# A change to a kernel

A Trainium2 kernel in raw Bass. Each change is traced through the code before it is run; then its result is given, and at the end why.

## The inputs

From the reference program:

~~~python
kernel_name = 'mk_decoder_preln_d4_seqx_r8_e74a7a'
~~~

The reference program's inputs, by name, type and shape:

~~~text
x: float32 [4, 512, 128]
ctx_1024: float32 [4, 32, 128]
mask_BxSxS2_bk0: bool [4, 512, 32]
mask_SxS2_ik1: int32 [512, 32]
L0_attn_ln1_g: float32 [128]
L0_attn_ln1_b: float32 [128]
L0_attn_wq: float32 [128, 128]
L0_attn_wk: float32 [128, 128]
L0_attn_wv: float32 [128, 128]
L0_attn_wo: float32 [128, 128]
L0_attn_ln2_g: float32 [128]
L0_attn_ln2_b: float32 [128]
L0_attn_w1: float32 [128, 512]
L0_attn_w2: float32 [512, 128]
L0_xattn_Wq: float32 [128, 128]
L0_xattn_Wkv: float32 [128, 256]
L0_xattn_Wproj: float32 [128, 128]
L0_xattn_bproj: float32 [128]
L0_ffn_gate_w: float32 [128, 8]
L0_ffn_gate_b: float32 [8]
L0_ffn_w1: float32 [8, 128, 1024]
L0_ffn_b1: float32 [8, 1024]
L0_ffn_w2: float32 [8, 512, 128]
L0_ffn_b2: float32 [8, 128]
L1_attn_rms_weight: float32 [128]
L1_attn_w_A: float32 [128, 128]
L1_attn_b_A: float32 [128]
L1_attn_w_x: float32 [128, 128]
L1_attn_w_sidegate: float32 [128, 128]
L1_attn_w_output: float32 [128, 128]
L1_attn_w_o: float32 [128, 128]
L1_xattn_Wq: float32 [128, 128]
L1_xattn_Wk: float32 [128, 128]
L1_xattn_Wv: float32 [128, 128]
L1_ffn_norm1_w: float32 [128]
L1_ffn_w1: float32 [512, 128]
L1_ffn_act_scale: float32 [1]
L1_ffn_act_bias: float32 [1]
L1_ffn_norm2_w: float32 [512]
L1_ffn_w2: float32 [128, 512]
L2_attn_qkv_w: float32 [3072, 128]
L2_attn_z_w: float32 [1024, 128]
L2_attn_b_w: float32 [8, 128]
L2_attn_a_w: float32 [8, 128]
L2_attn_conv_w: float32 [3072, 1, 4]
L2_attn_dt_bias: float32 [8]
L2_attn_A_log: float32 [8]
L2_attn_norm_w: float32 [128]
L2_attn_out_w: float32 [128, 1024]
L2_xattn_Wq: float32 [128, 128]
L2_xattn_bq: float32 [128]
L2_xattn_Wk: float32 [128, 128]
L2_xattn_bk: float32 [128]
L2_xattn_Wv: float32 [128, 128]
L2_xattn_bv: float32 [128]
L2_xattn_Wo: float32 [128, 128]
L2_xattn_bo: float32 [128]
L2_ffn_gate_w: float32 [64, 128]
L2_ffn_w_gate: float32 [64, 96, 128]
L2_ffn_w_up: float32 [64, 96, 128]
L2_ffn_w_down: float32 [64, 128, 96]
L3_attn_Wq: float32 [128, 128]
L3_attn_bq: float32 [128]
L3_attn_Wk: float32 [128, 128]
L3_attn_bk: float32 [128]
L3_attn_Wv: float32 [128, 128]
L3_attn_bv: float32 [128]
L3_attn_Wo: float32 [128, 128]
L3_attn_bo: float32 [128]
L3_attn_gamma: float32 [128]
L3_attn_beta: float32 [128]
L3_xattn_Wq: float32 [128, 128]
L3_xattn_bq: float32 [128]
L3_xattn_Wk: float32 [128, 128]
L3_xattn_bk: float32 [128]
L3_xattn_Wv: float32 [128, 128]
L3_xattn_bv: float32 [128]
L3_xattn_Wo: float32 [128, 128]
L3_xattn_bo: float32 [128]
L3_ffn_Wm: float32 [1536, 128]
L3_ffn_Wp: float32 [128, 1536]
L3_ffn_Wc1: float32 [32, 128]
L3_ffn_Wc2: float32 [1536, 32]
~~~

## The kernel

This version passes the check below. Parts that the changes do not touch are left out, as marked.

~~~python
from contextlib import ExitStack, contextmanager
import numpy as np
import concourse.bass as bass
from concourse import mybir
ALU = mybir.AluOpType
ACT = mybir.ActivationFunctionType
AX = mybir.AxisListType
F32 = mybir.dt.float32
F32R = mybir.dt.float32r
BF16 = mybir.dt.bfloat16
I32 = mybir.dt.int32
B, S, D, M = 4, 512, 128, 32
T = B * S
P = 128
NT, TB = T // P, S // P
H, HD = 16, 8
# ... lines 17 to 27 left out
def after(eng, sem, n):
    if n > 0:
        eng.wait_ge(sem, n)
# ... lines 31 to 37 left out
def sl(i, n=S):
    return slice(i * n, (i + 1) * n)
def norm(nc, k, src, dst, eps, inner=None, scaled=None, onto=None):
    with ExitStack() as mem, stage(nc, "centred squared var ln inv used ratio ln2 inv2 chain") as (block, s):
        sb = lambda n, w: mem.enter_context(nc.sbuf_tensor(f"{n}_{nc.next_id()}", [P, w], F32))
# ... lines 43 to 106 left out
        sb = lambda n, w: mem.enter_context(nc.sbuf_tensor(f"{n}_{nc.next_id()}", [P, w], F32))
# ... lines 108 to 184 left out
def l0_lookup_mlp(nc, k, h, y, x):
    C = 4
    with ExitStack() as mem, stage(nc, "up rounded grid act down chain done") as (block, s):
        sb = lambda n, w: mem.enter_context(nc.sbuf_tensor(f"{n}_{nc.next_id()}", [P, w], F32))
# ... lines 189 to 191 left out
        def _(pe):
            def down(i):
# ... lines 194 to 197 left out
                nc.tensor.matmul(k.ps[4 + b % 2][:, :], w2[:, sl(c, P)], g[:, sl(i % 3)], start=c == 0, stop=c == C - 1).then_inc(s["down"], 1)
            for i in range(B * C):
                after(pe, s["grid"], i - 3)
                nc.tensor.matmul(k.ps[i % 4][:, :], w1[:, sl(i % C, P)], h[:, sl(i // C)], start=True, stop=True).then_inc(s["up"], 1)
# ... lines 202 to 244 left out
def cross_attention(nc, k, xn, x, q, pre, names, scale, biased, mask=None, fill=0.0, spare=False):
# ... lines 246 to 248 left out
    with ExitStack() as mem:
        sb = lambda n, w, p=P: mem.enter_context(nc.sbuf_tensor(f"{n}_{nc.next_id()}", [p, w], F32))
# ... lines 251 to 253 left out
        with stage(nc, "repeated rows added spread") as (block, s):
            @block.vector
            def _(dve):
# ... lines 257 to 259 left out
                for b in range(B):
                    nc.vector.tensor_tensor(kbig[:, sl(b)].rearrange("p (h m) -> p h m", h=H),
                                            kt[:, sl(b, M)].unsqueeze(1).broadcast_to([P, H, M]),
                                            k.w["head_cols"].unsqueeze(2).broadcast_to([P, H, M]), ALU.mult).then_inc(s["spread"], 1)
                for b in range(B):
# ... lines 265 to 270 left out
                    nc.vector.tensor_tensor(vbig[:, sl(b)].rearrange("p (c e) -> p c e", c=4),
                                            v.unsqueeze(1).broadcast_to([P, 4, P]),
                                            k.w["head_rows"].rearrange("p (c e) -> p c e", c=4), ALU.mult).then_inc(s["spread"], 1)
                dve.wait_ge(s["spread"], 2 * B)
# ... lines 275 to 283 left out
        sems = "scores max_ready centred weights turned copied sums values log inv normed proj done chain"
        with stage(nc, sems) as (block, s):
            turned = k.ps[2:4]
            @block.tensor
            def _(pe):
# ... lines 289 to 308 left out
                def turn(i):
                    pe.wait_ge(s["weights"], i + 1)
# ... lines 311 to 316 left out
                    mm.then_inc(s["turned"], 1)
# ... lines 318 to 329 left out
            def _(dve):
# ... lines 331 to 343 left out
                for i in range(NT + 2 * TB):
# ... lines 345 to 352 left out
                    mx = rmax[:, sl(i, H)]
                    dve.wait_ge(s["scores"], i + 1)
                    after(dve, s["weights"], i - 1)
# ... lines 356 to 361 left out
                    link(nc.vector.tensor_reduce(mx, heads(sc), AX.X, ALU.max))
                    if spare:
                        link(nc.vector.tensor_scalar(mx, mx, 0.0, None, ALU.max))
                        nc.vector.tensor_scalar(d[:, (i % 2) * E + S:(i % 2 + 1) * E], mx, -1.0, None, ALU.mult)
                    nc.vector.tensor_tensor(heads(dd), heads(sc), mx.unsqueeze(2).broadcast_to([P, H, M]), ALU.subtract).then_inc(s["centred"], 1)
            @block.scalar
            def _(act):
                nc.scalar.preload_act_table_set(LN_EXP)
                def copy(i):
                    b, t = divmod(i, TB)
                    act.wait_ge(s["turned"], i + 1)
                    after(act, s["values"], b - 1)
                    dst = pt[:, (b % 2) * 4 * S:(b % 2 + 1) * 4 * S].rearrange("p (c t) -> p c t", c=4)[:, :, sl(t, P)]
                    ins = nc.scalar.activation(dst, turned[i % 2][:, :].rearrange("p (c t) -> p c t", c=4), ACT.Copy)
# ... lines 376 to 384 left out
                for i in range(NT + TB):
                    if i < NT:
                        w = S + (H if spare else 0)
                        act.wait_ge(s["centred"], i + 1)
                        after(act, s["turned"], i - 1)
                        nc.scalar.activation(p[:, (i % 2) * E:(i % 2) * E + w], d[:, (i % 2) * E:(i % 2) * E + w], ACT.Exp).then_inc(s["weights"], 1)
                    if 1 <= i <= NT:
                        copy(i - 1)
                    if i > TB and i % TB == 3:
                        invert(i // TB - 1)
def load_big(nc, k, name):
    with nc.Block() as block:
        @block.sync
        def _(sp):
            sp.dma_start(k.big[:, 0:k.ap[name].shape[1]], k.ap[name]).then_inc(k.big_loaded, 16)
def layer1(nc, k, x, y, a):
    norm(nc, k, x, y, 1e-5)
    cross_attention(nc, k, y, x, a, "L0_xattn_", ("Wq", "Wk", "Wv", "Wproj"), HD ** -0.5, False,
                    mask=k.mask0[:, :], fill=-1e30, spare=True)
def layer7(nc, k, x, y, a):
    norm(nc, k, x, y, 1e-5)
    cross_attention(nc, k, y, x, a, "L2_xattn_", ("Wq", "Wk", "Wv", "Wo"), HD ** -0.5, True,
                    mask=k.mask2[:, :], fill=-10000.0)
def layer10(nc, k, x, y, a):
# ... lines 409 to 421 stand in the diff
def three(nc, out, w_, data, cur, start, stop):
    (dh, dl), (ph, pl) = data, w_
    nc.tensor.matmul(out, pl, dh[:, cur], start=start, stop=False)
# ... lines 425 to 431 stand in the diff
    names = ("y_high y_low w_high w_low gate up silu h high low down weighted done logits shifted exps routed turned stored chain rep_0 rep_1 rep_2")
    table = nc.dram_tensor(f"routing_{nc.next_id()}", (G, T), F32).ap()
    with ExitStack() as mem, stage(nc, names) as (block, s):
# ... lines 435 to 444 stand in the diff
        gate_bias = lambda j: k.w["L0_ffn_b1"][:, j // C * 2 * C + C + j % C:][:, 0:1]
        up_bias = lambda j: k.w["L0_ffn_b1"][:, j // C * 2 * C + j % C:][:, 0:1]
        groups = N // PER
        @block.sync
        def _(sp):
            sp.wait_ge(s["turned"], 1)
            for tb in range(4):
                for odd in range(2):
                    src = wt[32 * tb + NT * odd:32 * tb + NT * (odd + 1), :].rearrange("p (e t) -> p e t", e=4)
                    dst = table.rearrange("(e o) (i u t) -> o u i e t", o=2, i=NT, u=4)[odd, tb]
                    sp.dma_start(dst, src).then_inc(s["stored"], 16)
            sp.wait_ge(s["stored"], 128)
            for q in range(groups):
                pair, e = divmod(q, G)
                after(sp, s["weighted"], 2 * (q - R + 1))
                tokens = slice(2 * pair * S, 2 * (pair + 1) * S)
# ... lines 461 to 467 stand in the diff
                mm = nc.tensor.matmul(k.ps[6][:, sl(i, G)], y[:, sl(i, P)], k.w["L0_ffn_gate_w"], start=True, stop=True)
            mm.then_inc(s["logits"], 1)
            for n in range(N + LAG):
                if n < N:
                    pe.wait_ge(s["w_low"], n // 2 + 1)
                    pe.wait_ge(s["y_low"], units[n][2] + 1)
                    after(pe, s["silu"], n - 1)
                    three(nc, gate_bank(n), (part(wh, n, 0), part(wl, n, 0)), (yh, yl), sl(n % 2), True, True).then_inc(s["gate"], 1)
                    after(pe, s["h"], n - 1)
                    three(nc, up_bank(n), (part(wh, n, 1), part(wl, n, 1)), (yh, yl), sl(n % 2), True, True).then_inc(s["up"], 1)
                m = n - LAG
                if m >= 0:
                    q, j = m // PER, units[m][1]
                    pe.wait_ge(s["low"], m + 1)
                    if j % C == 0:
                        after(pe, s["weighted"], 2 * (q - 2) + m % 2 + 1)
                        if q == 1:
                            pe.wait_ge(s["shifted"], 1)
                    three(nc, sums(q, m % 2), (part(wh, m, 2), part(wl, m, 2)), (hh, hl), sl(m % 3), j % C == 0, j % C == C - 1).then_inc(s["down"], 1)
        @block.scalar
        def _(act):
            def high(b):
                after(act, s["up"], 2 * J + b - 3 if b >= 2 else 0)
                nc.scalar.activation(yh[:, sl(b % 2)], y[:, sl(b)], ACT.Copy).then_inc(s["y_high"], 1)
            high(0)
            high(1)
            act.wait_ge(s["shifted"], 1)
            nc.scalar.activation(d[:, :], d[:, :], ACT.Exp).then_inc(s["exps"], 1)
            for n in range(N + 1):
                if n < N:
                    act.wait_ge(s["gate"], n + 1)
                    after(act, s["h"], n - 1)
                    nc.scalar.activation(sg[:, sl(n % 2)], gate_bank(n), ACT.Silu, bias=gate_bias(units[n][1])).then_inc(s["silu"], 1)
                if n == 2 * J - 1:
                    high(2)
                    high(3)
                if n:
                    act.wait_ge(s["h"], n)
                    after(act, s["down"], n - 3)
                    nc.scalar.activation(hh[:, sl((n - 1) % 3)], h[:, sl((n - 1) % 2)], ACT.Copy).then_inc(s["high"], 1)
        @block.vector
        def _(dve):
            link = Chain(dve, s["chain"])
            tile = lambda m: m.rearrange("p (t i) -> p t i", i=G)
            pair4 = lambda m: m.rearrange("p (t i j) -> p t i j", i=G, j=G)
            full = [P, NT, G, G]
            this = tile(lg[:, :]).unsqueeze(3).broadcast_to(full)
            other = tile(lg[:, :]).unsqueeze(2).broadcast_to(full)
            before = k.w["before8"].rearrange("p (i j) -> p i j", j=G).unsqueeze(1).broadcast_to(full)
            def low(b):
                dve.wait_ge(s["y_high"], b + 1)
                after(dve, s["up"], 2 * J + b - 3 if b >= 2 else 0)
                nc.vector.tensor_tensor(yl[:, sl(b % 2)], y[:, sl(b)], yh[:, sl(b % 2)].bitcast(F32), ALU.subtract).then_inc(s["y_low"], 1)
            def route(n):
                if n == 0:
                    link(nc.vector.tensor_tensor(pair4(gt), other, this, ALU.is_gt))
                elif n == 2:
                    link(nc.vector.tensor_tensor(pair4(eq), other, this, ALU.is_equal))
                elif n == 4:
                    link(nc.vector.tensor_tensor(pair4(eq), pair4(eq), before, ALU.mult))
                elif n == 6:
                    link(nc.vector.tensor_tensor(gt, gt, eq, ALU.add))
                elif n == 8:
                    link(nc.vector.tensor_reduce(rank[:, :], gt.rearrange("p (a j) -> p a j", j=G), AX.X, ALU.add))
                elif n == 9:
                    dve.wait_ge(s["exps"], 1)
                    link(nc.vector.scalar_tensor_tensor(out=d[:, :], in0=rank[:, :], scalar=2.0, in1=d[:, :], op0=ALU.is_lt, op1=ALU.mult))
                    link(nc.vector.tensor_reduce(tot[:, :], tile(d[:, :]), AX.X, ALU.add))
                elif n == 10:
                    link(nc.vector.reciprocal(tot[:, :], tot[:, :]))
                    link(nc.vector.tensor_tensor(w[:, :].rearrange("p (i t) -> p t i", i=G), tile(d[:, :]), tot[:, :].unsqueeze(2).broadcast_to([P, NT, G]), ALU.mult))
                elif n == 11:
                    nc.vector.transpose(wt[:, :], w[:, :]).then_inc(s["turned"], 1)
            def weigh(q, half):
                n = PER * (q + 1) - 2 + half
                dve.wait_ge(s["down"], n + 1)
                dve.wait_ge(s[f"rep_{q % R}"], 16 * (q // R + 1))
# ... lines 545 to 547 left out
            def add(q, half):
                b = units[PER * q + half][2]
                dve.wait_ge(s["weighted"], 2 * q + half + 1)
# ... lines 551 to 556 left out
            nc.vector.tensor_tensor(tile(d[:, :]), tile(lg[:, :]), mx[:, :].unsqueeze(2).broadcast_to([P, NT, G]), ALU.subtract).then_inc(s["shifted"], 1)
            for n in range(N + 18):
                if n < N:
# ... lines 560 to 563 left out
                    dve.wait_ge(s["silu"], n + 1)
                    dve.wait_ge(s["up"], n + 1)
                    after(dve, s["low"], n - 1)
                    nc.vector.scalar_tensor_tensor(out=h[:, cur], in0=up_bank(n), scalar=up_bias(units[n][1]), in1=sg[:, cur], op0=ALU.add, op1=ALU.mult).then_inc(s["h"], 1)
                if 1 <= n <= N:
                    m = n - 1
                    dve.wait_ge(s["high"], m + 1)
                    after(dve, s["down"], m - 2)
                    nc.vector.tensor_tensor(hl[:, sl(m % 3)], h[:, sl(m % 2)], hh[:, sl(m % 3)].bitcast(F32), ALU.subtract).then_inc(s["low"], 1)
                route(n)
                for q in range(groups):
                    step = n - PER * q - (FIRST_WEIGHED if q == 0 else 14)
# ... lines 576 to 578 left out
def layer3(nc, k, x, y, a):
    norm(nc, k, x, y, 1e-5, inner=(1e-5, k.w["L1_attn_rms_weight"], None, a))
    with ExitStack() as mem, stage(nc, "forget value side gate sig driven scanned gated proj done chain") as (block, s):
        sb = lambda n, w_: mem.enter_context(nc.sbuf_tensor(f"{n}_{nc.next_id()}", [P, w_], F32))
# ... lines 583 to 596 left out
        def _(act):
            for b in range(B):
                after(act, s["gated"], b - 1)
                for j, (sem, dst, bias) in enumerate(((s["forget"], fg, k.w["L1_attn_b_A"]), (s["side"], sd, 0.0), (s["gate"], gt, 0.0))):
                    act.wait_ge(sem, b + 1)
                    nc.scalar.activation(dst[:, sl(b % 2)], k.ps[j][:, :], ACT.Sigmoid, bias=bias).then_inc(s["sig"], 1)
# ... lines 603 to 621 left out
def layer4(nc, k, x, y, a):
    norm(nc, k, x, y, 1e-5)
    q = a
    with ExitStack() as mem:
        sb = lambda n, w_, p=P: mem.enter_context(nc.sbuf_tensor(f"{n}_{nc.next_id()}", [p, w_], F32))
        kt, v, p, pt, mx = sb("kt", B * M), sb("v", B * D, M), sb("p", NT * M), sb("pt", T, M), sb("mx", NT)
        project(nc, k, [(k.w["L1_xattn_Wk"], k.ctx, B * M, kt, None, 1.0), (k.w["L1_xattn_Wq"], y, T, q, None, D ** -0.5)])
        with stage(nc, "scores values centred exps weights turned copied out done chain vcopied") as (block, s):
# ... lines 630 to 657 left out
            def _(dve):
                link = Chain(dve, s["chain"])
                tile = lambda t: t[:, :].rearrange("p (t m) -> p t m", m=M)
                wide = mx[:, :].unsqueeze(2).broadcast_to([P, NT, M])
# ... lines 662 to 667 left out
                nc.vector.tensor_tensor(tile(p), tile(p), wide, ALU.mult).then_inc(s["weights"], 1)
# ... lines 669 to 671 left out
def layer5(nc, k, x, y, a):
    F, C = 512, 4
    norm(nc, k, x, y, 1e-5, inner=(1e-8, k.w["L1_ffn_norm1_w"], None, a))
    w1, w2 = k.w["L1_ffn_w1"], k.w["L1_ffn_w2"]
    with ExitStack() as mem:
        sb = lambda n, w_, dt=F32: mem.enter_context(nc.sbuf_tensor(f"{n}_{nc.next_id()}", [P, w_], dt))
        q1w, q2w, tmp = sb("q1w", F, BF16), sb("q2w", F, BF16), sb("tmp", F)
        part, wmean, wscale = sb("part", 2), sb("wmean", 2), sb("wscale", 2)
        with stage(nc, "abs summed total rounded chain") as (block, s):
            @block.scalar
            def _(act):
                for j, w in enumerate((w1, w2)):
                    after(act, s["abs"], j)
                    nc.scalar.activation(tmp[:, :], w, ACT.Abs, accum_out=part[:, j:j + 1]).then_inc(s["abs"], 1)
            @block.tensor
            def _(pe):
                pe.wait_ge(s["abs"], 2)
                nc.tensor.matmul(k.ps[0][:, 0:2], k.ones, part[:, :], start=True, stop=True).then_inc(s["total"], 1)
# ... lines 690 to 709 left out
        with stage(nc, names) as (block, s):
            col = lambda t, j, i: t[:, j * NT + i:j * NT + i + 1]
            four = lambda t, j, b: t[:, j * NT + b * TB:j * NT + (b + 1) * TB]
            wide = lambda t, j, b: four(t, j, b).unsqueeze(2).broadcast_to([P, TB, P])
            @block.tensor
            def _(pe):
                def turn(i):
# ... lines 717 to 719 left out
                    mm.then_inc(s["turned"], 1)
                turn(0)
                for i in range(B + 2):
                    if i < B:
# ... lines 724 to 729 left out
                        for t in range(TB):
                            n = i * TB + t
                            after(pe, s["relu"], n - 1)
                            nc.tensor.matmul(p_h[n % 2][:, :], q1t[:, (i % 2) * S + t * P:][:, 0:P], q1w[:, :], start=True, stop=True).then_inc(s["up"], 1)
                        if i < B - 1:
                            turn(i + 1)
                    if i >= 2:
                        pe.wait_ge(s["scaled"], i - 1)
# ... lines 738 to 741 left out
                    if 1 <= i <= B:
# ... lines 743 to 757 left out
                        mm.then_inc(s["down"], 1)
            @block.vector
            def _(dve):
# ... lines 761 to 767 left out
                def output(c):
                    dve.wait_ge(s["down"], c + 1)
                    nc.vector.tensor_tensor(tiles(o[:, :]), tiles(p_o[:, :]), wide(un, 1, c), ALU.mult).then_inc(s["scaled"], 1)
                    dve.wait_ge(s["back"], c + 1)
                    nc.vector.tensor_tensor(x[:, sl(c)], x[:, sl(c)], p_back[:, :], ALU.add).then_inc(s["added"], 1)
                for i in range(B + 2):
# ... lines 774 to 777 left out
                    if i < B:
                        dve.wait_ge(s["turned"], i + 1)
# ... lines 780 to 784 left out
                        nc.vector.tensor_scalar(q1[:, sl(i % 2)], f1[:, :], MAGIC + 127.0, MAGIC, ALU.min, ALU.subtract).then_inc(s["quant1"], 1)
# ... lines 786 to 803 left out
            def _(act):
                nc.scalar.preload_act_table_set(LN_EXP)
                def copy_turned(c):
                    for half in range(2):
                        act.wait_ge(s["q2_turned"], 2 * c + half + 1)
                        after(act, s["down"], c)
                        nc.scalar.activation(q2t[:, half * 2 * F:(half + 1) * 2 * F], p_q2[half][:, :].bitcast(BF16), ACT.Copy).then_inc(s["q2_copied"], 1)
                for i in range(B + 1):
                    if i < B:
                        act.wait_ge(s["q_turned"], i + 1)
                        after(act, s["up"], (i - 1) * TB)
                        nc.scalar.activation(q1t[:, sl(i % 2)], p_q, ACT.Copy).then_inc(s["q_copied"], 1)
                        after(act, s["hidden"], i - 1)
                        for t in range(TB):
                            n = i * TB + t
                            act.wait_ge(s["up"], n + 1)
# ... lines 820 to 835 left out
                        cur = sl(i, TB)
                        nc.scalar.activation(ss[:, cur], ss[:, cur], ACT.Ln, scale=1.0 / F, bias=k.eps[1e-8]).then_inc(s["log"], 1)
                        act.wait_ge(s["log"], i + 1)
                        nc.scalar.activation(r1[:, cur], ss[:, cur], ACT.Exp, scale=-0.5).then_inc(s["inv"], 1)
def layer8(nc, k, x, y, a):
    G, F, PAIRS, R, LAG = 64, 96, B // 2, 3, 3
    J, HALF = G * F // P, NT // 2
    norm(nc, k, x, y, 1e-5)
    rows_of = lambda j: [(e, max(j * P, e * F) - j * P, min((j + 1) * P, (e + 1) * F) - j * P)
                         for e in range(G) if e * F < (j + 1) * P and (e + 1) * F > j * P]
    units = [(pair, j, b) for pair in range(PAIRS) for j in range(J) for b in (2 * pair, 2 * pair + 1)]
    N = len(units)
    names = ("y_high y_low w_high w_low gate up silu even odd h high low down done logits shifted exps turned stored chain rep_0 rep_1 rep_2")
    table = nc.dram_tensor(f"routing_{nc.next_id()}", (G, T), F32).ap()
    with ExitStack() as mem, stage(nc, names) as (block, s):
        sb = lambda n, w_, dt=F32: mem.enter_context(nc.sbuf_tensor(f"{n}_{nc.next_id()}", [P, w_], dt))
        rep, yh, yl = sb("rep", 2 * R * S), sb("yh", 2 * S, F32R), sb("yl", 2 * S, F32R)
# ... lines 853 to 883 stand in the diff
                dst = rep[:, q % R * 2 * S:][:, 0:2 * S]
                for e, lo, hi in rows_of(j):
                    sp.dma_start(dst[lo:hi, :], table[e:e + 1, tokens].broadcast_to([hi - lo, 2 * S])).then_inc(s[f"rep_{q % R}"], 16)
        @block.gpsimd
        def _(pool):
            def split(m):
                j = m % J
                src = k.big[:, 0:3 * J * P].rearrange("p (w j e) -> p w j e", w=3, j=J)[:, :, j, :]
                high, low = (t[:, (m % 3) * 3 * P:][:, 0:3 * P].rearrange("p (w e) -> p w e", w=3) for t in (wh, wl))
                after(pool, s["down"], 2 * m - 4)
                nc.gpsimd.tensor_copy(high, src).then_inc(s["w_high"], 1)
                pool.wait_ge(s["w_high"], m + 1)
                nc.gpsimd.tensor_tensor(low, src, high.bitcast(F32), ALU.subtract).then_inc(s["w_low"], 1)
            pool.wait_ge(k.big_loaded, 32)
            split(0)
            split(1)
            for m in range(N // 2):
                n = 2 * m + 1
                pool.wait_ge(s["silu"], n + 1)
                pool.wait_ge(s[f"rep_{m % R}"], last[m])
                nc.gpsimd.tensor_tensor(spread_(m), spread_(m), spread(n), ALU.mult).then_inc(s["odd"], 1)
                if m + 2 < N // 2:
                    split(m + 2)
        @block.tensor
        def _(pe):
            for pair in range(PAIRS):
                for i in range(HALF):
                    mm = nc.tensor.matmul(k.ps[6 + pair][:, sl(i, G)], y[:, sl(pair * HALF + i, P)], k.w["L2_ffn_gate_w"], start=True, stop=True)
                mm.then_inc(s["logits"], 1)
            for n in range(N + LAG):
                if n < N:
# ... lines 915 to 918 left out
                    if n >= 3 and n % 2:
                        pe.wait_ge(s["even"], (n - 3) // 2 + 1)
                    elif n >= 3:
                        pe.wait_ge(s["silu"], n - 2)
                    three(nc, gate_bank(n), (part(wh, n, 0), part(wl, n, 0)), (yh, yl), sl(n % 2), True, True).then_inc(s["gate"], 1)
                    after(pe, s["low"], n - 2)
                    three(nc, up_bank(n), (part(wh, n, 1), part(wl, n, 1)), (yh, yl), sl(n % 2), True, True).then_inc(s["up"], 1)
                m = n - LAG
                if m >= 0:
                    pair, j, b = units[m]
                    pe.wait_ge(s["low"], m + 1)
                    if j == 0:
                        after(pe, s["done"], 2 * pair)
                    three(nc, sums(b), (part(wh, m, 2), part(wl, m, 2)), (hh, hl), sl(m % 3), j == 0, j == J - 1).then_inc(s["down"], 1)
        @block.scalar
        def _(act):
            def high(b):
                after(act, s["up"], 2 * J + b - 3 if b >= 2 else 0)
# ... lines 937 to 945 stand in the diff
                    after(act, s["h"], n - 3)
                    out = spread_(n // 2) if n % 2 else gate_bank(n)
                    nc.scalar.activation(out, gate_bank(n), ACT.Silu).then_inc(s["silu"], 1)
                if n == 2 * J - 1:
                    high(2)
                    high(3)
                if n:
                    act.wait_ge(s["h"], n)
                    after(act, s["down"], n - 3)
                    nc.scalar.activation(hh[:, sl((n - 1) % 3)], up_bank(n - 1), ACT.Copy).then_inc(s["high"], 1)
        @block.vector
        def _(dve):
            link = Chain(dve, s["chain"])
            tile = lambda t: t.rearrange("p (t i) -> p t i", i=G)
            wide = mx[:, 0:HALF].unsqueeze(2).broadcast_to([P, HALF, G])
            def low(b):
                dve.wait_ge(s["y_high"], b + 1)
                nc.vector.tensor_tensor(yl[:, sl(b % 2)], y[:, sl(b)], yh[:, sl(b % 2)].bitcast(F32), ALU.subtract).then_inc(s["y_low"], 1)
            def shift(pair):
                most = mx[:, pair * HALF:(pair + 1) * HALF]
                logits = tile(k.ps[6 + pair])
                dve.wait_ge(s["logits"], pair + 1)
                link(nc.vector.tensor_reduce(most, logits, AX.X, ALU.max))
                nc.vector.tensor_tensor(tile(sc[:, sl(pair)]), logits, most.unsqueeze(2).broadcast_to([P, HALF, G]), ALU.subtract).then_inc(s["shifted"], 1)
            def route(pair, step):
                mine = sc[:, sl(pair)]
                if step == 0:
# ... lines 973 to 1038 stand in the diff
    norm(nc, k, x, y, 1e-5)
    with ExitStack() as mem:
        sb = lambda n, w_, dt=F32: mem.enter_context(nc.sbuf_tensor(f"{n}_{nc.next_id()}", [P, w_], dt))
        g, beta, nbeta, gam, ngam, rest, tot = (sb(n, NT * HH) for n in ("g", "beta", "nbeta", "gam", "ngam", "rest", "tot"))
        delta_gates(nc, k, y, g, beta, nbeta, gam, ngam, rest, tot, HH)
        W = HH * P
        free = k.big[:, 24 * S:36 * S]
        bufs = {n: sb(n, W)[:, :] for n in ("nn", "us", "left")}
        for n in ("at", "vv", "kt"):
            bufs[n] = [sb(n, W)[:, :] for _ in range(2)]
        for n in ("nt", "t", "tt", "yy"):
            bufs[n] = sb(n, HH * 32)[:, :]
        bufs["low"] = bufs["y7"] = sb("low", HH * 64)[:, :]
        bufs["ea"] = [a[:, 0:W], a[:, W:2 * W]]
        bufs["state"] = free[:, 0:4 * W]
        bufs["ex"], bufs["qs"] = free[:, 4 * W:5 * W], [free[:, 5 * W:6 * W], k.spare[:, 0:W]]
        bufs["z"] = sb("z", W)[:, :]
        bufs["tapped"] = [k.mask0[:, 0:256], k.mask0[:, 256:512], k.spare[:, W:W + 256]]
        bufs["ss"], bufs["rstd"] = sb("ss", HH)[:, :], sb("rstd", HH)[:, :]
        delta_rule(nc, k, x, y, bufs, g, beta, nbeta, gam, ngam, rest, tot, HH)
    load_big(nc, k, "big2")
def delta_gates(nc, k, y, g, beta, nbeta, gam, ngam, rest, tot, HH):
    W = NT * HH
    with ExitStack() as mem, stage(nc, "ba shifted exps lns bexp aexp g_ready sums decays chain") as (block, s):
        sb = lambda n, w_: mem.enter_context(nc.sbuf_tensor(f"{n}_{nc.next_id()}", [P, w_], F32))
# ... lines 1064 to 1074 left out
        def _(act):
# ... lines 1076 to 1083 left out
            for j, dst in enumerate((gam, rest, tot)):
                nc.scalar.activation(dst[:, :], k.ps[1][:, sl(j, P)], ACT.Exp).then_inc(s["decays"], 1)
        @block.vector
        def _(dve):
# ... lines 1088 to 1090 left out
            wide = lambda c: c.unsqueeze(1).broadcast_to([P, NT, HH])
# ... lines 1092 to 1108 left out
def delta_rule(nc, k, x, y, bufs, g, beta, nbeta, gam, ngam, rest, tot, HH):
# ... lines 1110 to 1115 left out
    table = (two(DECAY, -2, -1) + two(LOGS, 0, 1) + two(EXP, 1, 2) + two(KEEP, 2, 3) + two(KK, 2, 3) + two(EA, 3, 4) + two(SCALE, 4, 5)
# ... lines 1117 to 1125 left out
    with stage(nc, names) as (block, s):
        nn, nt, t, tt, yy, low, y7, state, us, ex, left, z, ss_, rstd_ = (bufs[n] for n in (
# ... lines 1128 to 1138 left out
        wide = lambda m: m.unsqueeze(1).broadcast_to([P, GH, P])
# ... lines 1140 to 1145 left out
        pairs = UNITS // 2
# ... lines 1147 to 1167 left out
        def _(sp):
            for n in range(2 * UNITS):
                sp.wait_ge(s["z_out"], n + 1)
                sp.dma_start(zs[sl(n // 2, P), sl(n % 2)], zbuf(n)).then_inc(s["z_stored"], 16)
            sp.wait_ge(s["z_stored"], 16 * 2 * UNITS)
            for u in range(UNITS):
                after(sp, s["gated"], 2 * u)
                sp.dma_start(z, zs[sl(u, P), :]).then_inc(s["z_loaded"], 16)
        @block.gpsimd
        def _(pool):
            def whole(i):
                c = clip(i, 1)
                pool.wait_ge(s["scaled"], i + 1)
# ... lines 1181 to 1184 left out
            nc.gpsimd.memset(low, 0.0).then_inc(s["zeroed"], 1)
# ... lines 1186 to 1189 left out
            for slot, u, phase, n in steps():
# ... lines 1191 to 1193 left out
                elif phase == DECAY:
                    after(pool, s["at"], nth(u - 1, n))
                    nc.gpsimd.tensor_tensor(heads4(ex[:, sl(n)]), wide(k.w["after"]), each(g, u, n), ALU.mult).then_inc(s["gs"], 1)
# ... lines 1197 to 1201 left out
                elif phase == SCALE:
                    pool.wait_ge(s["ea_raw"], nth(u, n))
                    pool.wait_ge(s["kept"], nth(u, 1))
                    half = heads4(ea[u][:, sl(n)])
# ... lines 1206 to 1236 left out
        def _(pe):
# ... lines 1238 to 1256 left out
            for slot, u, phase, n in steps():
# ... lines 1258 to 1319 left out
                elif phase == RISE6:
                    pe.wait_ge(s["t_new"], merge(u, 3))
                    for h in range(HH):
                        for j in (0, 2):
                            rows, down = sl(j, C32), sl(j + 1, C32)
                            mm = small(bank(3)[down, sl(h, C32)], ea[u][rows, h * P + down.start:h * P + down.stop], t[rows, sl(h, C32)], j * C32, (j + 1) * C32)
                    mm.then_inc(s["y"], 1)
                elif phase == MERGE6:
                    pe.wait_ge(s["y_copied"], rise(u, 4))
                    pe.wait_ge(s["tt_new"], merge(u, 3))
                    for h in range(HH):
                        cols = sl(h, C32)
                        for j in (1, 3):
                            rows, up = sl(j, C32), sl(j - 1, C32)
# ... lines 1334 to 1566 left out
def causal_attention(nc, k, y, a):
    GROUPS, UNITS, KEEP, LAG = 4, 16, 4, 3
# ... lines 1569 to 1574 left out
    with ExitStack() as mem, stage(nc, names) as (block, s):
        sb = lambda n, w, dt=F32: mem.enter_context(nc.sbuf_tensor(f"{n}_{nc.next_id()}", [P, w], dt))
        qj = [k.big[:, sl(b, 4 * S)] for b in range(B)]
        kd = [k.big[:, 16 * S + b * S:][:, 0:S] for b in range(B)]
        mx = [k.big[:, 20 * S + b * S:][:, 0:S] for b in range(B)]
# ... lines 1580 to 1582 left out
        part, qbias, later4 = sb("part", TB * 3 * H), sb("qbias", 4), sb("later4", S, BF16)
# ... lines 1584 to 1586 left out
        def _(pool):
# ... lines 1588 to 1594 left out
            def spread(b):
                pool.wait_ge(s["v_out"], b + 1)
                after(pool, s["summed"], UNITS * (b - 1))
                for odd in range(2):
                    dst = vj[b % 2][:, :].rearrange("p (n e) -> p n e", e=64)[:, :, 40 * odd:40 * odd + 8]
                    src = a[:, sl(b)].rearrange("p (n e) -> p n e", e=16)[:, :, 8 * odd:8 * odd + 8]
                    ins = nc.gpsimd.tensor_copy(dst, src)
                ins.then_inc(s["v_spread"], 1)
# ... lines 1603 to 1710 left out
        def _(act):
# ... lines 1712 to 1725 left out
            for u in range(B * UNITS):
                w = (TB - u % TB) * P
                for p in range(2):
# ... lines 1729 to 1732 left out
                    src = both(n).rearrange("p (g q) -> p g q", g=2)[:, :, 0:w]
                    dst = pt[u % KEEP][:, sl(p, 2 * S)].rearrange("p (g q) -> p g q", g=2)[:, :, 0:w]
                    nc.scalar.activation(dst, src, ACT.Exp, scale=-1.0).then_inc(s["weights"], 1)
        @block.vector
        def _(dve):
# ... lines 1738 to 1741 left out
            def most(b, n):
                i, kind, key, w, js, gp = looks[n]
                at = b * LOOKS + n
                src = both(at).rearrange("p (g j w) -> p g j w", g=2, w=w)
                first = (i * 3 + kind) * H + gp * 8 + js[1]
                dst = part[:, first:first + 8].rearrange("p (g j) -> p g j", g=2)[:, :, 0:len(js)] if js[1] == 0 else \
# ... lines 1748 to 1754 left out
            def shift(b):
                dve.wait_ge(s["m_turned"], b + 1)
                for j in range(GROUPS):
                    nc.vector.scalar_tensor_tensor(out=qj[b][:, sl(j)], in0=k.ps[7], scalar=spare[:, j:j + 1], in1=qj[b][:, sl(j)],
                                                   op0=ALU.mult, op1=ALU.subtract).then_inc(s["q_shifted"], 1)
# ... lines 1760 to 1780 left out
            for u in range(B * UNITS + 10):
                b, m = divmod(u, UNITS)
                v = u - LAG
                if v >= 0 and v % 8 == 7 and v < B * UNITS:
                    half = v // 8
# ... lines 1786 to 1801 left out
def layer11(nc, k, x, y, a):
    F, R, K, CAND, ROUNDS = 1536, 32, 512, 32, 6
    C = F // P
# ... lines 1805 to 1807 left out
    with ExitStack() as mem:
        sb = lambda n, w_, dt=F32, p=P: mem.enter_context(nc.sbuf_tensor(f"{n}_{nc.next_id()}", [p, w_], dt))
# ... lines 1810 to 1824 left out
        def map_pe(pe, s, blocks):
            N = B * blocks
            def down(n):
# ... lines 1828 to 1831 left out
                nc.tensor.matmul(k.ps[4 + b % 2][:, :], wp[:, sl(c, P)], h[:, sl(n % 2)], start=c == 0, stop=c == blocks - 1).then_inc(s["down"], 1)
            for n in range(N):
                after(pe, s["act"], n - 3)
                nc.tensor.matmul(k.ps[n % 4][:, :], wm[:, sl(n % blocks, P)], y[:, sl(n // blocks)], start=True, stop=True).then_inc(s["up"], 1)
# ... lines 1836 to 1962 left out
def program(nc, ap, out, cols, first, last):
    with ExitStack() as mem:
        sb = lambda n, w, dt=F32, p=P: mem.enter_context(nc.sbuf_tensor(n, [p, w], dt))
        k = Kit()
        k.w = {}
        stored = nc.alloc_semaphore("stored")
# ... lines 1969 to 2031 left out
def more_parts(parts, f, vec, kblocks, rows):
# ... lines 2033 to 2064 left out
    up = np.concatenate([wo[16:], wo[:16]])
# ... lines 2066 to 2084 left out
def more_arrays(arrays, f, kblocks):
    at = np.arange(32)
    low = [(at[:, None] >> (n + 1) == at[None] >> (n + 1)) & (at[:, None] >> n & 1 == 1) & (at[None] >> n & 1 == 0) for n in range(5)]
# ... lines 2088 to 2091 left out
    wide = w1.shape[2] // 2
# ... lines 2093 to 2141 left out
~~~

## The check

Each version is built for the chip and then run in the instruction-level simulator with its race detector on. The run must end, and the outputs must be finite and agree with the reference within bounds. A version can fail by a data race, a semaphore race, a deadlock, NaN or inf, wrong values, a read of memory that it has not written, or a refusal by the build. The simulator fills memory that was never written with NaN and refuses most reads of bytes that still belong to an earlier tile.

## Change 1, to the kernel above

~~~diff
--- before.py
+++ after.py
@@ -409,13 +409,13 @@
     load_big(nc, k, "big3")
     norm(nc, k, x, y, 1e-5)
     cross_attention(nc, k, y, x, a, "L3_xattn_", ("Wq", "Wk", "Wv", "Wo"), HD ** -0.5, True)
-def split_weights(nc, k, pool, s, wh, wl, J, pairs, loaded):
+def split_weights(nc, k, pool, s, wh, wl, J, pairs, loaded, slots):
     pool.wait_ge(k.big_loaded, loaded)
     for m in range(pairs * J):
         j = m % J
         src = k.big[:, 0:3 * J * P].rearrange("p (w j e) -> p w j e", w=3, j=J)[:, :, j, :]
-        high, low = (t[:, (m % 3) * 3 * P:][:, 0:3 * P].rearrange("p (w e) -> p w e", w=3) for t in (wh, wl))
-        after(pool, s["down"], 2 * m - 4)
+        high, low = (t[:, (m % slots) * 3 * P:][:, 0:3 * P].rearrange("p (w e) -> p w e", w=3) for t in (wh, wl))
+        after(pool, s["down"], 2 * (m - slots + 1))
         nc.gpsimd.tensor_copy(high, src).then_inc(s["w_high"], 1)
         pool.wait_ge(s["w_high"], m + 1)
         nc.gpsimd.tensor_tensor(low, src, high.bitcast(F32), ALU.subtract).then_inc(s["w_low"], 1)
@@ -425,7 +425,7 @@
     nc.tensor.matmul(out, ph, dl[:, cur], start=False, stop=False)
     return nc.tensor.matmul(out, ph, dh[:, cur], start=False, stop=stop)
 def layer2(nc, k, x, y, a):
-    G, C, J, PAIRS, R, LAG, FIRST_WEIGHED = 8, 4, 32, B // 2, 3, 3, 18
+    G, C, J, PAIRS, R, LAG, FIRST_WEIGHED, WS = 8, 4, 32, B // 2, 3, 3, 18, 4
     norm(nc, k, x, y, 1e-5)
     units = [(pair, j, b) for pair in range(PAIRS) for j in range(J) for b in (2 * pair, 2 * pair + 1)]
     N, PER = len(units), 2 * C
@@ -435,10 +435,10 @@
         sb = lambda n, w_, dt=F32: mem.enter_context(nc.sbuf_tensor(f"{n}_{nc.next_id()}", [P, w_], dt))
         rep, yh, yl = sb("rep", 2 * R * S), sb("yh", 2 * S, F32R), sb("yl", 2 * S, F32R)
         sg, h, hh, hl = a[:, 0:2 * S], a[:, 2 * S:4 * S], sb("hh", 3 * S, F32R), sb("hl", 3 * S, F32R)
-        wh, wl = sb("wh", 3 * 3 * P, F32R), sb("wl", 3 * 3 * P, F32R)
+        wh, wl = sb("wh", WS * 3 * P, F32R), sb("wl", WS * 3 * P, F32R)
         lg, d, rank, w, wt, mx, tot = (sb(n, c) for n, c in (("lg", NT * G), ("d", NT * G), ("rank", NT * G), ("w", G * NT), ("wt", P), ("mx", NT), ("tot", NT)))
         left, gt, eq = (k.big[:, 3 * J * P + lo:][:, 0:n] for lo, n in ((0, S), (S, NT * G * G), (S + NT * G * G, NT * G * G)))
-        part = lambda t, n, i: t[:, (n // 2 % 3 * 3 + i) * P:][:, 0:P]
+        part = lambda t, n, i: t[:, (n // 2 % WS * 3 + i) * P:][:, 0:P]
         gate_bank, up_bank = (lambda n: k.ps[2 * (n % 2)]), (lambda n: k.ps[2 * (n % 2) + 1])
         sums = lambda q, half: k.ps[4 + q % 2 * 2 + half]
         spread = lambda q, half: rep[:, (q % R * 2 + half) * S:][:, 0:S]
@@ -461,7 +461,7 @@
                 sp.dma_start(rep[:, q % R * 2 * S:][:, 0:2 * S], table[e:e + 1, tokens].broadcast_to([P, 2 * S])).then_inc(s[f"rep_{q % R}"], 16)
         @block.gpsimd
         def _(pool):
-            split_weights(nc, k, pool, s, wh, wl, J, PAIRS, 16)
+            split_weights(nc, k, pool, s, wh, wl, J, PAIRS, 16, WS)
         @block.tensor
         def _(pe):
             for i in range(NT):
@@ -853,31 +853,32 @@
         hh, hl = sb("hh", 3 * S, F32R), sb("hl", 3 * S, F32R)
         wh, wl = sb("wh", 3 * 3 * P, F32R), sb("wl", 3 * 3 * P, F32R)
         sc, sel, top, mx = sb("sc", 2 * S), sb("sel", S), sb("top", NT * 4), sb("mx", NT)
+        every = sb("every", HALF)
         scaled, spread_ = (lambda m: a[:, sl(m % 2)]), (lambda m: a[:, sl(2 + m % 2)])
         part = lambda t, n, i: t[:, (n // 2 % 3 * 3 + i) * P:][:, 0:P]
         gate_bank = lambda n: k.ps[(0, 2, 6)[n % 3]]
         up_bank = lambda n: k.ps[(1, 3, 7)[n % 3]]
         sums = lambda b: k.ps[4 + b % 2]
         spread = lambda n: rep[:, (n // 2 % R * 2 + n % 2) * S:][:, 0:S]
+        sel_part = lambda tb, half: sel[32 * tb:32 * (tb + 1), :].rearrange("p (i o t) -> p o i t", i=HALF, o=2)[:, half]
+        table_part = lambda pair, tb, half: table[32 * half:32 * (half + 1), sl(pair, HALF * P)].rearrange("e (i u t) -> u e i t", i=HALF, u=4)[tb]
         loads, last = [0] * R, []
         for q in range(N // 2):
             loads[q % R] += len(rows_of(q % J))
             last.append(16 * loads[q % R])
         @block.sync
         def _(sp):
-            def store(pair):
+            def store(pair, halves):
                 sp.wait_ge(s["turned"], pair + 1)
-                for tb in range(4):
-                    for half in range(2):
-                        src = sel[32 * tb:32 * (tb + 1), :].rearrange("p (i o t) -> p o i t", i=HALF, o=2)[:, half]
-                        dst = table[32 * half:32 * (half + 1), sl(pair, HALF * P)].rearrange("e (i u t) -> u e i t", i=HALF, u=4)[tb]
-                        sp.dma_start(dst, src).then_inc(s["stored"], 16)
+                for half in halves:
+                    for tb in range(4):
+                        sp.dma_start(table_part(pair, tb, half), sel_part(tb, half)).then_inc(s["stored"], 16)
                 sp.wait_ge(s["stored"], 128 * (pair + 1))
-            store(0)
+            store(0, (0,))
             for q in range(N // 2):
                 pair, j = divmod(q, J)
                 if q == J - 10:
-                    store(1)
+                    store(1, (0, 1))
                 after(sp, s["even"], q - R + 1)
                 after(sp, s["odd"], q - R + 1)
                 tokens = slice(2 * pair * S, 2 * (pair + 1) * S)
@@ -937,9 +938,14 @@
                 nc.scalar.activation(yh[:, sl(b % 2)], y[:, sl(b)], ACT.Copy).then_inc(s["y_high"], 1)
             high(0)
             high(1)
-            for pair in range(PAIRS):
+            def weights(pair):
                 act.wait_ge(s["shifted"], pair + 1)
                 nc.scalar.activation(sc[:, sl(pair)], sc[:, sl(pair)], ACT.Exp).then_inc(s["exps"], 1)
+            weights(0)
+            act.wait_ge(s["turned"], 1)
+            for tb in range(4):
+                act.dma_start(table_part(0, tb, 1), sel_part(tb, 1)).then_inc(s["stored"], 16)
+            weights(1)
             for n in range(N + 1):
                 if n < N:
                     act.wait_ge(s["gate"], n + 1)
@@ -973,66 +979,65 @@
                     dve.wait_ge(s["exps"], pair + 1)
                     if pair:
                         dve.wait_ge(s["stored"], 128)
-                    link(nc.vector.tensor_reduce(mx[:, 0:HALF], tile(mine), AX.X, ALU.add))
-                elif step == 1:
-                    link(nc.vector.reciprocal(mx[:, 0:HALF], mx[:, 0:HALF]))
-                elif step == 2:
-                    link(nc.vector.tensor_tensor(tile(mine), tile(mine), wide, ALU.mult))
-                elif step in (3, 4):
-                    for i in range(HALF // 2 * (step - 3), HALF // 2 * (step - 2)):
+                    link(nc.vector.tensor_reduce(every[:, :], tile(mine), AX.X, ALU.add))
+                elif step in (1, 2):
+                    for i in range(HALF // 2 * (step - 1), HALF // 2 * step):
                         ins = nc.vector.max(top[:, sl(i, 8)], mine[:, sl(i, G)])
                     link(ins)
-                elif step in (5, 6, 7, 8):
-                    for i in range(HALF // 4 * (step - 5), HALF // 4 * (step - 4)):
+                elif step in (3, 4, 5, 6):
+                    for i in range(HALF // 4 * (step - 3), HALF // 4 * (step - 2)):
                         ins = nc.vector.match_replace(out=sel[:, sl(i, G)], in_to_replace=top[:, sl(i, 8)], in_values=mine[:, sl(i, G)], imm_value=-1.0)
                     link(ins)
+                elif step == 7:
+                    link(nc.vector.scalar_tensor_tensor(out=mine, in0=sel[:, :], scalar=0.0, in1=mine, op0=ALU.is_lt, op1=ALU.mult))
+                elif step == 8:
+                    link(nc.vector.tensor_reduce(mx[:, 0:HALF], tile(mine), AX.X, ALU.add))
                 elif step == 9:
-                    link(nc.vector.scalar_tensor_tensor(out=mine, in0=sel[:, :], scalar=0.0, in1=mine, op0=ALU.is_lt, op1=ALU.mult))
+                    link(nc.vector.scalar_tensor_tensor(out=mx[:, 0:HALF], in0=every[:, :], scalar=1e-20, in1=mx[:, 0:HALF], op0=ALU.mult, op1=ALU.add))
+                    link(nc.vector.reciprocal(mx[:, 0:HALF], mx[:, 0:HALF]))
                 elif step == 10:
-                    link(nc.vector.tensor_reduce(mx[:, 0:HALF], tile(mine), AX.X, ALU.add))
+                    link(nc.vector.tensor_tensor(tile(mine), tile(mine), wide, ALU.mult))
                 elif step == 11:
-                    link(nc.vector.tensor_scalar(mx[:, 0:HALF], mx[:, 0:HALF], 1e-20, None, ALU.add))
-                    link(nc.vector.reciprocal(mx[:, 0:HALF], mx[:, 0:HALF]))
-                elif step == 12:
-                    link(nc.vector.tensor_tensor(tile(mine), tile(mine), wide, ALU.mult))
-                elif step == 13:
                     nc.vector.transpose(sel[:, :], mine).then_inc(s["turned"], 1)
             def finish(pair):
                 dve.wait_ge(s["down"], 2 * J * (pair + 1))
                 for b in (2 * pair, 2 * pair + 1):
                     nc.vector.tensor_tensor(x[:, sl(b)], x[:, sl(b)], sums(b), ALU.add).then_inc(s["done"], 1)
+            def h(n):
+                dve.wait_ge(s["up"], n + 1)
+                if n % 2:
+                    dve.wait_ge(s["odd"], n // 2 + 1)
+                else:
+                    dve.wait_ge(s["even"], n // 2 + 1)
+                other = spread_(n // 2) if n % 2 else scaled(n // 2)
+                nc.vector.tensor_tensor(up_bank(n), up_bank(n), other, ALU.mult).then_inc(s["h"], 1)
+            def rest(n):
+                dve.wait_ge(s["high"], n + 1)
+                after(dve, s["down"], n - 2)
+                nc.vector.tensor_tensor(hl[:, sl(n % 3)], up_bank(n), hh[:, sl(n % 3)].bitcast(F32), ALU.subtract).then_inc(s["low"], 1)
+            shift(0)
+            for step in range(12):
+                route(0, step)
             low(0)
             low(1)
-            for pair in range(PAIRS):
-                shift(pair)
-            for step in range(14):
-                route(0, step)
-            for n in range(N + 2):
-                if n == 2 * J:
+            shift(1)
+            for m in range(N // 2):
+                if m == J:
                     low(2)
                     low(3)
-                if n < N and n % 2 == 0:
-                    dve.wait_ge(s["silu"], n + 1)
-                    dve.wait_ge(s[f"rep_{n // 2 % R}"], last[n // 2])
-                    nc.vector.tensor_tensor(scaled(n // 2), gate_bank(n), spread(n), ALU.mult).then_inc(s["even"], 1)
-                m = n - 1
-                if 0 <= m < N:
-                    dve.wait_ge(s["up"], m + 1)
-                    if m % 2:
-                        dve.wait_ge(s["odd"], m // 2 + 1)
-                    else:
-                        dve.wait_ge(s["even"], m // 2 + 1)
-                    other = spread_(m // 2) if m % 2 else scaled(m // 2)
-                    nc.vector.tensor_tensor(up_bank(m), up_bank(m), other, ALU.mult).then_inc(s["h"], 1)
-                m = n - 2
-                if m >= 0:
-                    dve.wait_ge(s["high"], m + 1)
-                    after(dve, s["down"], m - 2)
-                    nc.vector.tensor_tensor(hl[:, sl(m % 3)], up_bank(m), hh[:, sl(m % 3)].bitcast(F32), ALU.subtract).then_inc(s["low"], 1)
-                if n >= 12 and n % 3 == 0:
-                    route(1, (n - 12) // 3)
-                if n == 2 * J + 3:
+                dve.wait_ge(s["silu"], 2 * m + 1)
+                dve.wait_ge(s[f"rep_{m % R}"], last[m])
+                nc.vector.tensor_tensor(scaled(m), gate_bank(2 * m), spread(2 * m), ALU.mult).then_inc(s["even"], 1)
+                if m:
+                    rest(2 * m - 1)
+                h(2 * m)
+                if m >= 6 and m % 2 == 0:
+                    route(1, (m - 6) // 2)
+                rest(2 * m)
+                h(2 * m + 1)
+                if m == J + 2:
                     finish(0)
+            rest(N - 1)
             finish(1)
 def layer6(nc, k, x, y, a):
     HH = 8
~~~

### Trace

1. The hunks in order.
   - `split_weights` gains `slots`: slot `m % slots`, wait `down >= 2*(m-slots+1)`.
   - layer2 gets `WS` = 4: `wh`, `wl` and `part` use four slots, and the call passes `WS`.
   - layer8 adds `every` [P, 8], `sel_part` and `table_part`. SP's `store(0, (0,))` issues only half 0.
   - ScalarE issues the four half-1 DMAs between `weights(0)` and `weights(1)`.
   - `route` is reordered into steps 0 to 11 using `every`, `mx`, `sel`, `top`.
   - The DVE main loop becomes a loop over m with `h(n)`, `rest(n)`, `low`, `finish`. It touches banks 0 to 7 and `even`, `h`, `low`, `done`.

2. layer2 weight slots. Pair m is read by units 2m and 2m+1. Slot `m % 4` was last used by pair m-4, whose units are 2m-8 and 2m-7. Their final reads are the down matmuls, so `down >= 2m-6` is needed, and `2*(m-4+1)` = 2m-6. For m = 3 the threshold is 0 and slot 3 is fresh. For m = 4 it is 2, covering units 0 and 1. For m = 63 it is 120, covering units 118 and 119. `part` reads `n // 2 % WS * 3 + i`, the same slots. The last index is (3*3+2)*P + P = 12P, the tile width. `w_high` and `w_low` are still counted per m. Sound.

3. Space. `wh` and `wl` each grow by 384 fp32, 3 KiB per partition together, and `every` adds 32 bytes. The other residents are left out, so the total cannot be formed.

4. Split store. Can `stored >= 128` be met early? SP posts 4 x 16 = 64 and ScalarE 4 x 16 = 64. Nothing else posts before SP passes 128, since `store(1, (0, 1))` comes later. The Trainium skill's DMA page says only the full count means that all data landed; 128 is the sum of all eight, so no partial mix reaches it. The second store adds 128 and waits for 256. ScalarE may issue a plain DMA (HWDGE). It waits `turned >= 1` first, and DVE next rewrites `sel` in `route(1, 3)`, after step 0 of pair 1 waited for 128. Closed.

5. Start order. DVE runs `shift(0)` and needs `logits` 1, which PE posts at once. ScalarE runs `high(0)`, `high(1)`, then `weights(0)` on `shifted` 1. DVE's `route(0, 0)` waits `exps` 1, and step 11 posts `turned` 1, which frees ScalarE's DMAs. DVE continues with `low(0)`, `low(1)` (`y_high` already posted) and `shift(1)`, which gives `shifted` 2 for `weights(1)`. No cycle. Banks 6 and 7 are first overwritten at n = 2; the wait for that would be in lines 915 to 918, which are left out.

6. `route` contents. `every` is written in step 0 before step 9 reads it. `mx[:, 0:8]` is written in step 8, added to in step 9, inverted, then read through `wide`. With E the sum of all exps and T the selected sum, the old result is (e/E)/(T/E + 1e-20) = e/(T + 1e-20 E), which the new form matches. Scaling by a positive number keeps the top-8 order. `shift(1)` writes `mx[:, 8:16]`, disjoint. The values agree.

7. Main loop, middle trip m = 10. `even(10)` waits `silu` 21; PE's gate(20) needs `silu >= 18`, and up(20) is not required by it. `rest(19)` waits `high` 20. `h(20)` needs up(20), so `low >= 18`, posted. `rest(20)` waits `high` 21; ScalarE first performs silu(21), needing gate(21), which waits `even >= 10`, posted by even(9). `h(21)` needs up(21), `low >= 19`, and `odd` 11, which Pool gives after silu(21). PE's down(18) at iteration 21 needs `low` 19, posted. The ordinary trip flows.

8. Pair boundary for `y`. At m = 48, `low(2)` waits `y_high` 3. ScalarE's `high(2)` at n = 95 waits `up >= 95` and `high(3)` waits 96. up(95) needs `low >= 93`, posted by rest(92). Both pass before `rest(94)` waits `high` 95. PE's gate(96) then receives its new `y` parts. Closed.

9. `finish(0)`. J = 64*96/128 = 48 and N = 192, with 96 units per pair. Is the `done` wait still reachable? PE's iteration n = 99 issues gate(99) and up(99), then handles m = 99-3 = 96, which is unit (1, 0, 2). There `if j == 0: after(pe, s["done"], 2 * pair)` waits `done >= 2`. PE goes no further until both increments come.

10. DVE posts them only in `finish(0)`, now under `if m == J + 2`, so m = 50, after `h(2 * m + 1)` = `h(101)`. Trip 50 begins with `dve.wait_ge(s["silu"], 2 * m + 1)`, that is `silu >= 101`, so silu(100) must be done. ScalarE's silu(100) waits `gate >= 101`, so PE's gate(100), issued in iteration 100. PE is still inside iteration 99, waiting for `done` 2.

11. Can something else release it? The removed loop called `finish(0)` at n = 2J+3 = 99, after only `h(98)` and `rest(97)`; neither needs iteration 100. In the new loop trip 49 ends with `h(99)`, which needs up(99), available in iteration 99 before the block. `down >= 96` is also available, since down(95) is issued in iteration 98 after rest(95). So DVE truly arrives at trip 50 with `done` 0. `done` is raised only in `finish`. The cycle is DVE on silu(100), ScalarE on gate(100), PE on `done` 2, DVE's `finish(0)`. It needs no particular timing.

12. Remaining: `rest(N - 1)` = rest(191) and `finish(1)` waiting `down >= 192` would be consistent if reached. Calls of `route(1, step)` with step above 11 do nothing, and `turned` 2 at m = 28 precedes SP's need at q = 38.

13. Weighing: the split store, the routing and the fourth weight slot hold on the printed lines. The moved `finish(0)` closes a three-engine wait cycle on every schedule, in layer8 at unit 96. The forecast is that the run stops there, with PE waiting for `done`, ScalarE for `gate` and DVE for `silu`.

Verdict before the run: it deadlocks (chance of passing: 3 in 100).

### Result

The version deadlocked.

~~~text
DeadlockException: Deadlock detected!
simulate(): machine quiescent with 13 timeline(s) still parked — deadlock:
  Core 0: ACT waits for PE, PE waits for DVE, DVE waits for ACT.
  The program has branches, so an instruction said to be still to come may never run.
  Core 0: ACT is stuck at I-26279 (EventSemaphore, just before kernel.py:954): gate_21868 (Sem107) is 100 and must be >= 101. PE I-24375 (Matmult, kernel.py:426) would add 1, but comes 6 instructions after I-24367, where PE is stuck; 91 more instructions would add to it.
  Core 0: PE is stuck at I-24367 (Matmult, kernel.py:424): done_21877 (Sem116) is 0 and must be >= 2. DVE I-27684 (TensorTensor, kernel.py:1005) would add 1, but comes 10 instructions after I-27669, where DVE is stuck; 3 more instructions would add to it.
  Core 0: DVE is stuck at I-27669 (EventSemaphore, just before kernel.py:1030): silu_21870 (Sem109) is 100 and must be >= 101. ACT I-26280 (Activation, kernel.py:954) would add 1, but comes 1 instruction after I-26279, where ACT is stuck;
~~~

## Trying a fix

Steps 10 and 11 found this. ACT's gate at 100 of 101 is step 10's silu(100), PE's done at 0 of 2 is step 9's wait, and DVE's silu at 100 of 101 opens trip 50. `finish(0)` must run in trip 49, before that wait.

~~~diff
--- before.py
+++ after.py
@@ -1036,5 +1036,5 @@
                 rest(2 * m)
                 h(2 * m + 1)
-                if m == J + 2:
+                if m == J + 1:
                     finish(0)
             rest(N - 1)
~~~

In trip 49, `h(99)` and `rest(98)` need only gate(99) and up(99), which PE issues before its `done` wait. `finish(0)` needs down(95), issued in iteration 98 after `rest(95)`. Both `done` increments then release down(96), and bank 4 is read before it is overwritten. Space and counts stay the same. The remaining risk is a race or a wrong value later in the kernel that the stop hid, most likely where left-out waits guard banks 6 and 7. Chance of passing: 88 in 100.

The patched version passed the check.

The run confirms that `finish(0)` after `h(99)` lets `done` reach 2; the patched version was not run on a chip. The patch cures the fault and gives up no part of the change. In the forecast, "need only gate(99) and up(99)" is false: `h(99)` also waits for `odd` 50, which Pool posts after silu(99) and the `rep_1` loads, and `rest(98)` for `high` 99. The remark on banks 6 and 7 guesses at left-out lines.

## Why change 1 failed

The rule comes from the code: a wait must not depend on an increment that another engine has queued behind a wait of its own, when that second wait needs, directly or through a third engine, something queued behind the first. The removed loop kept to it by calling `finish(0)` at n = 99, before any need of silu(100). A chip would hang as well (not run there): the Trainium skill's page on hangs names an unsatisfiable set of semaphore waits as a usual cause.

The trace in hindsight. The forecast was right, by the real cause. Steps 9 to 11 decided it, and they hold. Step 3 could form no space total, and step 5 left the bank 6 and 7 wait to left-out lines. The patched version keeps the split store, the `every` route and the four weight slots, and it passes. So the space fits, and the check objects to none of those places; the pass does not stand in for a run on a chip. The trace named no second fault, and the run showed none.

To carry over. When a loop is regrouped, or an increment in it moves, recompute for each moved increment which waits now stand before it. Compare them, through every engine between, with what the engine that waits for the increment has already issued when it blocks. Here the boundary between two accumulation groups was the place.
